# A change to a kernel

A Trainium2 kernel in raw Bass. Each change is traced through the code before it is run; then its result is given, and at the end why.

## The inputs

From the reference program:

~~~python
kernel_name = 'mk_macaron_d1_jaxref_r8_55cd96'
~~~

The reference program's inputs, by name, type and shape:

~~~text
L0_attn_x: float32 [8, 512, 128]
L0_attn_w_qkv: float32 [3072, 128]
L0_attn_w_fproj: float32 [64, 32]
L0_attn_b_fproj: float32 [64]
L0_attn_w_out: float32 [128, 1024]
L0_attn_b_out: float32 [128]
L0_ffn_gate_w: float32 [8, 128]
L0_ffn_we_gate: float32 [8, 128, 128]
L0_ffn_we_up: float32 [8, 128, 128]
L0_ffn_we_down: float32 [8, 128, 128]
L0_ffn_ws_gate: float32 [256, 128]
L0_ffn_ws_up: float32 [256, 128]
L0_ffn_ws_down: float32 [128, 256]
~~~

## The kernel

This version passes the check below. Parts that the changes do not touch are left out, as marked.

~~~python
from contextlib import ExitStack
import concourse.bass as bass
from concourse import mybir
F32 = mybir.dt.float32
F32R = mybir.dt.float32r
BF16 = mybir.dt.bfloat16
I32 = mybir.dt.int32
ALU = mybir.AluOpType
ACT = mybir.ActivationFunctionType
AX = mybir.AxisListType
P = 128
B, T, D = 8, 512, 128
TT = T // P
HEADS, DH = 16, 64
INNER = HEADS * DH
PAIRS = HEADS // 2
NF = 32
E, NSH, TOPK = 8, 2, 2
GROUPS = NSH + E
CAPACITY = -(-5 * B * T * TOPK // (4 * E))
EPS = 1e-5
QSCALE = DH ** -0.5
UNITS = 2 * TT
PARTS = 4
LAG = 3
NP = 4
SPLIT3 = 3
RSQRT_MAGIC = 0x5F3759DF
NEWTON = 3
ROUTE_STEPS = 21
LN_STAGES = 7 + 3 * NEWTON
LN_STEPS = TT + 7 + 2 + 4 * NEWTON + TT - 1
class Steps:
    def __init__(self, eng, sem, base=0):
        self.eng, self.sem, self.base, self.n = eng, sem, base, 0
    def mark(self, ins):
        ins.then_inc(self.sem, 1)
        self.n += 1
    def wait(self):
        self.eng.wait_ge(self.sem, self.base + self.n)
    def link(self, ins):
        self.mark(ins)
        self.wait()
def macaron(nc, x, w_gate_up, w_down, gate_t, w_qk, w_v, w_out, b_out, fproj, bproj,
            rope, fourier, consts, consts_b, sel, out):
    with ExitStack() as ctx:
        def sb(name, shape, dt=F32):
            return ctx.enter_context(nc.sbuf_tensor(name, shape, dt))
        def sem(name):
            return ctx.enter_context(nc.semaphore(name))
        x_tok = sb("x_tok", [P, B, TT, D])
# ... lines 52 to 58 left out
        qk_hi = sb("qk_hi", [P, PAIRS, PARTS, P], F32R)
        qk_lo = sb("qk_lo", [P, PAIRS, PARTS, P], F32R)
        v_hi = sb("v_hi", [P, INNER], F32R)
        v_lo = sb("v_lo", [P, INNER], F32R)
        wo = sb("wo", [P, PAIRS, D])
        bo = sb("bo", [P, 1])
        rope_t = sb("rope_t", [P, 2, T])
        fenc = sb("fenc", [P, 2, T])
        ident = sb("ident", [P, P])
# ... lines 68 to 70 left out
        lower = sb("lower", [P, E, E])
        sel_b = sb("sel_b", [P, E, P], BF16)
        x_hi = sb("x_hi", [P, T], F32R)
        x_lo = sb("x_lo", [P, T], F32R)
        xn = sb("xn", [P, TT, D])
        y_t = xn[:].rearrange("p t d -> p (t d)")
# ... lines 77 to 86 left out
        st_qk = work[:, 0:PAIRS * PARTS * P].rearrange("p (a b n) -> p a b n", a=PAIRS, b=PARTS)
        st_v = work[:, 4096:4096 + INNER]
        st_gu = work[:, 4096 + INNER:4096 + INNER + 2 * GROUPS * P]
        prob = sb("prob", [P, NP, T])
# ... lines 91 to 95 left out
        pair_gt = sb("pair_gt", [P, TT, E, E])
        pair_ge = sb("pair_ge", [P, TT, E, E])
        small = sb("small", [P, 8, TT])
        mask_b = sb("mask_b", [P, TT, E], BF16)
        count_b = sb("count_b", [P, E], BF16)
        count = sb("count", [P, E])
        tile_n = sb("tile_n", [P, E])
        comb3 = sb("comb3", [P, TT, SPLIT3, E], BF16)
# ... lines 104 to 117 left out
        bank = [ctx.enter_context(nc.psum_tensor(f"bank{i}", [P, T], F32)) for i in range(8)]
        in_x, in_ffn, in_att, in_small = sem("in_x"), sem("in_ffn"), sem("in_att"), sem("in_small")
        consts_ready = sem("consts_ready")
        w_hi_ready, w_lo_ready = sem("w_hi_ready"), sem("w_lo_ready")
        fenc_ps, fenc_ready = sem("fenc_ps"), sem("fenc_ready")
        dve_step = {ph: sem(f"dve_step_{ph}") for ph in ("setup", "f1", "att", "f2")}
# ... lines 124 to 129 left out
        def setup_sync(sp):
# ... lines 131 to 139 left out
            sp.dma_start(wo[:].rearrange("p g d -> p (g d)"), w_out).then_inc(in_att, 16)
        def setup_act(act):
# ... lines 142 to 144 left out
            act.dma_start(lower[:].rearrange("p a b -> p (a b)"), consts[1][:, 0:E * E]).then_inc(in_small, 16)
# ... lines 146 to 149 left out
            act.dma_start(bo[:], b_out).then_inc(in_small, 16)
            act.wait_ge(in_small, 11 * 16)
            nc.scalar.activation(gate_hi[:], gate_w[:], ACT.Copy).then_inc(w_hi_ready, 1)
# ... lines 153 to 162 stand in the diff
            nc.scalar.activation(fenc[:, 0, :], fenc[:, 1, :], ACT.Copy, scale=QSCALE).then_inc(fenc_ready, 1)
        def setup_dve(dve):
            nc.vector.memset(ones_b[:], 1.0).then_inc(consts_ready, 1)
            nc.vector.memset(comb_t[:], 0.0).then_inc(consts_ready, 1)
            dve.wait_ge(w_hi_ready, 1)
            nc.vector.tensor_tensor(gate_lo[:], gate_w[:], gate_hi[:], ALU.subtract).then_inc(w_lo_ready, 1)
            dve.wait_ge(w_hi_ready, 2)
            nc.vector.tensor_tensor(gu_lo[:].rearrange("p g n -> p (g n)"), st_gu,
                                    gu_hi[:].rearrange("p g n -> p (g n)"), ALU.subtract).then_inc(w_lo_ready, 1)
# ... lines 172 to 182 stand in the diff
        def norm_stage(steps, n, xb):
            even, odd = stats[:, :, 0:3], stats[:, :, 3:6]
            steps.wait()
            if n == 0:
                for t in range(TT):
                    steps.mark(nc.vector.bn_stats(stats[:, t, :], xb(t)))
            elif n == 1:
                steps.mark(nc.vector.tensor_tensor(mv[:, :, 0], even[:, :, 1], odd[:, :, 1], ALU.add))
                steps.mark(nc.vector.tensor_tensor(mv[:, :, 1], even[:, :, 1], odd[:, :, 1], ALU.subtract))
                steps.mark(nc.vector.tensor_tensor(ve[:], even[:, :, 2], odd[:, :, 2], ALU.add))
            elif n == 2:
                steps.mark(nc.vector.tensor_scalar(mean[:], mv[:, :, 0], 0.5, None, ALU.mult))
                steps.mark(nc.vector.tensor_scalar(rs[:], ve[:], 1.0 / D, EPS, ALU.mult, ALU.add))
                steps.mark(nc.vector.tensor_tensor(nt[:, 0, :], mv[:, :, 1], mv[:, :, 1], ALU.mult))
            elif n == 3:
                steps.mark(nc.vector.scalar_tensor_tensor(ve[:], nt[:, 0, :], 0.25, rs[:], ALU.mult, ALU.add))
            elif n == 4:
                steps.mark(nc.vector.tensor_scalar(rsi[:], ve[:].bitcast(I32), 1, None, ALU.logical_shift_right))
            elif n == 5:
                steps.mark(nc.vector.tensor_scalar(rs[:].bitcast(I32), rsi[:], -1, RSQRT_MAGIC, ALU.mult, ALU.add))
            elif n < LN_STAGES - 1:
                if n % 3 == 0:
                    steps.mark(nc.vector.tensor_tensor(nt[:, 0, :], ve[:], rs[:], ALU.mult))
                    steps.mark(nc.vector.tensor_scalar(nt[:, 2, :], rs[:], -0.5, None, ALU.mult))
                elif n % 3 == 1:
                    steps.mark(nc.vector.tensor_tensor(nt[:, 1, :], nt[:, 0, :], rs[:], ALU.mult))
                else:
                    steps.mark(nc.vector.scalar_tensor_tensor(rs[:], nt[:, 1, :], -3.0, nt[:, 2, :],
                                                              ALU.add, ALU.mult))
            else:
                for t in range(TT):
                    last = nc.vector.tensor_scalar(xn[:, t, :], xb(t), mean[:, t:t + 1], rs[:, t:t + 1],
                                                   ALU.subtract, ALU.mult)
                    if t < TT - 1:
                        steps.mark(last)
                return last
        def layer_norm(steps, xb):
# ... lines 220 to 226 stand in the diff
                "gated", "weight_ps", "hidden", "hid_hi_ready", "hid_lo_ready", "y_ps", "y_copied",
                "yt_ps", "x_done")}
            G, U, C = (bank[0], bank[1]), (bank[2], bank[3]), (bank[4], bank[5])
            Y, M = bank[6], bank[7]
# ... lines 231 to 244 stand in the diff
                with eng.Fori(0, B - 1) as b:
                    for k in range(OPEN, GROUPS):
                        step(b, k, True, True)
                    for k in range(OPEN):
                        step(b + 1, k, True, True)
                for k in range(OPEN, GROUPS):
                    step(B - 1, k, True, False)
# ... lines 252 to 254 left out
            def behind(b, k, lag):
                return (b, k - lag) if k >= lag else (b - 1, k - lag + GROUPS)
            def of_batch(ap, b):
                return ap[:, bass.ds(b & 1, 1), :].rearrange("p a t -> p (a t)")
            def pe(pe):
                def front(b):
                    pe.wait_ge(s["xn_ready"], b + 1)
                    for t in range(TT):
                        ins = nc.tensor.transpose(M[:, t * P:(t + 1) * P], xn[:, t, :], ident[:])
                    ins.then_inc(s["xt_ps"], 1)
# ... lines 265 to 296 left out
                def combine_t(b):
                    pe.wait_ge(s["comb_parts"], b + 1)
                    for t in range(TT):
                        ins = nc.tensor.transpose(M_comb[:, t * P:(t + 1) * P],
                                                  comb3[:, t, :, :].rearrange("p a e -> p (a e)"), ident_b[:])
                    ins.then_inc(s["comb_ps"], 1)
                def weights(b, k, before):
                    e = k - NSH
                    if e == 0:
                        pe.wait_ge(s["comb_ready"], b + 1)
                    if e >= 2 or before:
                        pe.wait_ge(s["hidden"], b * E + max(e - 1, 0))
                    if k == NSH + 1 and before:
                        pe.wait_ge(s["x_done"], b)
                    nc.tensor.matmul(C[k % 2][:], sel_b[:, e, :], comb_t[:],
                                     start=True, stop=True).then_inc(s["weight_ps"], 1)
                def project(b, k, before):
                    pe.wait_ge(s["hid_lo_ready"], group(b, k + 1))
                    if k == 0 and before:
                        pe.wait_ge(s["y_copied"], b)
                    for n, (w, a) in enumerate(((down_hi, hid_hi), (down_lo, hid_hi), (down_hi, hid_lo))):
                        ins = nc.tensor.matmul(Y[:], w[:, k, :], a[:, k % 2, :], start=(k == 0 and n == 0),
                                               stop=(k == GROUPS - 1 and n == 2))
                    ins.then_inc(s["y_ps"], 1)
                def transpose_y(b):
                    pe.wait_ge(s["y_copied"], b)
                    pe.wait_ge(s["hidden"], b * E)
                    for t in range(TT):
# ... lines 325 to 343 stand in the diff
                        if k == GATE_AT:
                            gate(b + 1)
# ... lines 346 to 351 stand in the diff
                    transpose_y(b)
                if tag == "f1":
# ... lines 354 to 359 stand in the diff
                groups(pe, step, end)
            def act(act):
                def x_high(b):
                    act.wait_ge(s["xt_ps"], b + 1)
                    nc.scalar.activation(of_batch(x2_hi, b), M[:], ACT.Copy).then_inc(s["x_hi_ready"], 1)
                def copy_logits(b):
                    act.wait_ge(s["logits_t"], b + 1)
                    nc.scalar.activation(log_t, M[:], ACT.Copy).then_inc(s["logits_copied"], 1)
# ... lines 368 to 370 left out
                def silu(b, k, before):
                    act.wait_ge(s["gu_ps"], group(b, k + 1))
                    if before or k >= 2:
                        act.wait_ge(s["gated"], group(b, k - 1))
                    nc.scalar.activation(act_g[:, k % 2, :], G[k % 2][:], ACT.Silu).then_inc(s["silu"], 1)
                def hidden_high(b, k, before):
                    if k < NSH:
                        act.wait_ge(s["gated"], group(b, k + 1))
                    else:
                        act.wait_ge(s["hidden"], b * E + (k - NSH + 1))
                    if before or k >= 2:
                        act.wait_ge(s["y_ps"], group(b, k - 1))
                    nc.scalar.activation(hid_hi[:, k % 2, :], hid[:, k % 2, :], ACT.Copy)\
                      .then_inc(s["hid_hi_ready"], 1)
                def copy_y(b):
# ... lines 386 to 403 stand in the diff
                x_high(0)
                copy_logits(0)
                exponentials(0)
                if tag == "f2":
                    act.wait_ge(q_split, B * PAIRS)
                    act.wait_ge(k_own_low, B * PAIRS)
                    act.wait_ge(k_far_high, B * PAIRS)
                groups(act, step, end)
            def dve(dve):
                big, small_t = (lambda n: route[:, n]), (lambda n: small[:, n, :])
                per_e = lambda ap: ap.unsqueeze(2).broadcast_to([P, TT, E])
                logits = M[:].rearrange("p (t c) -> p t c", t=TT)[:, :, 0:E]
                before_it = M_log.rearrange("p (t e) -> p t e", e=E)
                def x_low(b):
# ... lines 418 to 477 stand in the diff
                    dve.wait_ge(s["comb_ps"], b + 1)
                    if before:
                        dve.wait_ge(s["weight_ps"], b * E)
                    nc.vector.tensor_copy(comb_t[0:SPLIT3 * E, :], M_comb).then_inc(s["comb_ready"], 1)
                def gated(b, k, before):
                    dve.wait_ge(s["silu"], group(b, k + 1))
                    if k < NSH:
                        if before:
                            dve.wait_ge(s["hid_lo_ready"], group(b, k - 1))
                        dst = hid
                    else:
                        if before or k >= NSH + 2:
                            dve.wait_ge(s["hidden"], b * E + max(k - NSH - 1, 0))
                        dst = prod
                    nc.vector.tensor_tensor(dst[:, k % 2, :], act_g[:, k % 2, :], U[k % 2][:],
                                            ALU.mult).then_inc(s["gated"], 1)
                def weighted(b, k):
                    dve.wait_ge(s["weight_ps"], b * E + (k - NSH + 1))
                    dve.wait_ge(s["gated"], group(b, k + 1))
                    dve.wait_ge(s["hid_lo_ready"], group(b, k - 1))
                    nc.vector.tensor_tensor(hid[:, k % 2, :], prod[:, k % 2, :], C[k % 2][:],
                                            ALU.mult).then_inc(s["hidden"], 1)
                def residual(b):
                    dve.wait_ge(s["yt_ps"], b)
# ... lines 502 to 554 stand in the diff
            def pool(pool):
                def hidden_low(b, k, before):
# ... lines 557 to 559 left out
                    nc.gpsimd.tensor_tensor(hid_lo[:, k % 2, :], hid[:, k % 2, :], hid_hi[:, k % 2, :],
                                            ALU.subtract).then_inc(s["hid_lo_ready"], 1)
# ... lines 562 to 568 left out
                for k in range(2, GROUPS):
                    hidden_low(B - 1, k, True)
            def sync(sp):
                if last:
                    with sp.Fori(0, B) as b:
                        sp.wait_ge(s["x_done"], b + 1)
# ... lines 575 to 581 stand in the diff
                "v_ps", "v_ready", "scores", "maxes", "probs", "pt_ps", "pt_ready", "o_ps",
                "rec_ready", "rec_t_ps", "rec_t_ready", "rec_ps", "rec_copied", "o_ready",
                "y_ps", "y_copied", "yt_ps", "x_done")}
# ... lines 585 to 590 stand in the diff
            OWN = (slice(0, DH), slice(DH, P))
            FAR = (slice(DH, P), slice(0, DH))
            PARTS_AT = {0: (0,), 1: (1,), 2: (2, 3)}
            PART_BANK = (J, R, J, R)
# ... lines 595 to 605 stand in the diff
                with eng.Fori(0, B - 1) as b:
                    for j in range(OPEN, PAIRS):
                        pair(b, j, 2, True)
                    for j in range(OPEN):
                        pair(b + 1, j, 2, True)
                for j in range(OPEN, PAIRS):
                    pair(B - 1, j, 2, False)
# ... lines 613 to 615 left out
            def pe(pe):
                def front(b):
                    pe.wait_ge(s["xn_ready"], b + 1)
                    for t in range(TT):
                        ins = nc.tensor.transpose(J[:, t * P:(t + 1) * P], xn[:, t, :], ident[:])
                    ins.then_inc(s["xt_ps"], 1)
# ... lines 622 to 630 left out
                def values(b, half, t):
                    if t:
                        pe.wait_ge(s["v_ready"], b * (2 * TT) + (half * TT + t))
                    cols = slice(half * T, (half + 1) * T)
# ... lines 635 to 680 left out
                def project_out(b, j):
                    pe.wait_ge(s["o_ready"], b * PAIRS + (j + 1))
# ... lines 683 to 692 stand in the diff
                    batch_before = not (isinstance(b, int) and b == 0)
                    for u in range(UNITS):
                        scores(b, j, u, before == 0)
                        if nxt:
                            if u == 0 and j == PAIRS - 1:
                                pe.wait_ge(s["x_lo_ready"], b + 2)
# ... lines 699 to 721 left out
                        if before == 2 and u == 6:
                            if j == 2 and batch_before:
                                pe.wait_ge(s["x_done"], b)
                            project_out(b, j - 2)
# ... lines 726 to 732 stand in the diff
                        transposes(b, j, u)
                    pe.wait_ge(s["rec_copied"], b * PAIRS + j)
                    transpose_reciprocals(b, j)
                    project_out(b, j - 1)
                    for k in range(TT):
# ... lines 738 to 748 stand in the diff
                    values(0, 0, t)
                pairs(pe, pair, end)
            def act(act):
                def x_high(b):
                    act.wait_ge(s["xt_ps"], b + 1)
                    nc.scalar.activation(x_hi[:], J[:], ACT.Copy).then_inc(s["x_hi_ready"], 1)
# ... lines 755 to 758 left out
                def exponentials(b, j, u, first):
# ... lines 760 to 762 left out
                    nc.scalar.activation(prob[:, u % NP, :], S[u % 2][:], ACT.Exp,
                                         bias=neg_max[:, j % 2, u:u + 1],
                                         accum_out=den[:, j % 2, u:u + 1]).then_inc(s["probs"], 1)
                def move(b, j, u):
                    h, qt = divmod(u, TT)
                    act.wait_ge(s["pt_ps"], unit_of(b, j, u + 1))
                    nc.scalar.activation(pt[:, j % 2, h, :, qt * P:(qt + 1) * P],
                                         PT[u % 2][:].rearrange("p (k q) -> p k q", q=P),
                                         ACT.Copy).then_inc(s["pt_ready"], 1)
                def far_high(b, j):
                    act.wait_ge(s["added"], b * (2 * PAIRS) + (2 * j + 1))
                    for h in range(2):
                        ins = nc.scalar.activation(k_hh[FAR[h], j % 2, h, :], rope_tmp[OWN[h], 2, :], ACT.Copy)
                    ins.then_inc(k_far_high, 1)
                def copy_reciprocals(b, j):
                    act.wait_ge(s["rec_t_ps"], b * PAIRS + (j + 1))
                    nc.scalar.activation(rec_t[0:SPLIT3 * UNITS, :], R_t, ACT.Copy).then_inc(s["rec_t_ready"], 1)
                def spread_reciprocals(b, j, before):
                    act.wait_ge(s["rec_ps"], b * PAIRS + (j + 1))
# ... lines 782 to 790 stand in the diff
                    for u in range(UNITS):
                        exponentials(b, j, u, before == 0)
                        if j in V_PAIR and u in V_AT and (more or j != PAIRS - 1):
                            values(b + 1 if j == PAIRS - 1 else b, V_PAIR[j], V_AT.index(u))
                        if (j, u) == (FRONT_PAIR, FRONT_UNIT) and more:
                            x_high(b + 1)
# ... lines 797 to 803 left out
                            spread_reciprocals(b, j - 1, before)
# ... lines 805 to 820 stand in the diff
                pairs(act, pair, end)
            def dve(dve):
                def x_low(b):
                    dve.wait_ge(s["x_hi_ready"], b + 1)
                    nc.vector.tensor_tensor(x_lo[:], J[:], x_hi[:], ALU.subtract).then_inc(s["x_lo_ready"], 1)
                def rope_part(b, j, i):
                    dve.wait_ge(s["qk_ps"], b * (PAIRS * PARTS) + (j * PARTS + i + 1))
                    nc.vector.tensor_tensor(rope_tmp[:, ORDER[i], :], PART_BANK[i][:], rope_t[:, ORDER[i] % 2, :],
                                            ALU.mult).then_inc(s["roped"], 1)
# ... lines 830 to 876 left out
                    nc.vector.tensor_tensor(xb, Y[:], xb, ALU.add).then_inc(s["x_done"], 1)
                    dve.wait_ge(s["x_done"], b)
                def pair(b, j, before, more):
                    nxt = more or j < PAIRS - 1
                    batch_before = not (isinstance(b, int) and b == 0)
                    for u in range(UNITS):
# ... lines 883 to 893 left out
                        if (j, u) == (FRONT_PAIR, FRONT_UNIT) and more:
                            x_low(b + 1)
                        if j == 2 and u == 2 and batch_before:
                            residual(b)
                        if more and (j, u) in NORM_AT:
# ... lines 899 to 904 stand in the diff
                    for n in range(REC_STEPS):
                        reciprocals(b, j, n)
# ... lines 907 to 916 stand in the diff
                k_far_low(0, 0)
                q_high(0, 0)
                q_low(0, 0)
                for j in range(OPEN):
                    pair(0, j, min(j, 2), True)
                first = steps.n
                per = LN_STEPS + (REC_STEPS - 1 + 4) * PAIRS
                with dve.Fori(0, B - 1) as b:
                    steps = Steps(dve, step_sem, b * per + first)
# ... lines 926 to 934 left out
            def pool(pool):
                def rotate(g, parity):
# ... lines 937 to 940 left out
                    nc.gpsimd.tensor_tensor(tmp(2), tmp(2), tmp(3), ALU.add).then_inc(s["added"], 1)
                    pool.wait_ge(s["roped"], g * PARTS + PARTS)
                    steps.link(nc.gpsimd.tensor_tensor(tmp(1), tmp(1), fenc[:, 0, :], ALU.add))
                    nc.gpsimd.tensor_tensor(tmp(0), tmp(0), tmp(1), ALU.add).then_inc(s["added"], 1)
                    pool.wait_ge(s["added"], g * 2 + 2)
                    pool.wait_ge(s["own_high"], g + 1)
                    steps.link(nc.gpsimd.tensor_tensor(k_ll[OWN[0], parity, 0, :], tmp(2)[OWN[0]],
                                                       k_hh[OWN[0], parity, 0, :], ALU.subtract))
                    nc.gpsimd.tensor_tensor(k_ll[OWN[1], parity, 1, :], tmp(2)[OWN[1]],
                                            k_hh[OWN[1], parity, 1, :], ALU.subtract).then_inc(k_own_low, 1)
                    pool.wait_ge(k_own_low, g + 1)
                pool.wait_ge(fenc_ready, 2)
# ... lines 953 to 962 stand in the diff
            ffn2["sync"](sp)
        @block.scalar
        def _(act):
            setup_act(act)
            ffn1["scalar"](act)
            att["scalar"](act)
# ... lines 969 to 986 left out
def kernel(L0_attn_x, L0_attn_w_qkv, L0_attn_w_fproj, L0_attn_b_fproj, L0_attn_w_out, L0_attn_b_out,
# ... lines 988 to 1014 left out
    ident = np.eye(P, dtype=np.float32)
    lower = np.zeros((P, P), np.float32)
    lower[:, :E * E] = (np.arange(E)[None, :] < np.arange(E)[:, None]).reshape(-1)
    before = np.triu(np.ones((P, P), np.float32), 1)
# ... lines 1019 to 1041 left out
    for name, v in arrays.items():
        v = np.ascontiguousarray(v)
        inputs[f"in_{name}"] = v
        args.append(nc.dram_tensor(f"in_{name}", v.shape, mybir.dt.from_np(v.dtype), kind="ExternalInput").ap())
# ... lines 1046 to 1049 left out
~~~

## The check

Each version is built for the chip and then run in the instruction-level simulator with its race detector on. The run must end, and the outputs must be finite and agree with the reference within bounds. A version can fail by a data race, a semaphore race, a deadlock, NaN or inf, wrong values, a read of memory that it has not written, or a refusal by the build. The simulator fills memory that was never written with NaN and refuses most reads of bytes that still belong to an earlier tile. The race detector takes semaphore waits and drains, with what follows from them, as order. Queue order serves between TensorE's matmuls and transposes, except in the row-tile case below; on another engine it does not order a compute instruction's write after an earlier compute instruction's read, whatever the distance. It also counts as data races, when nothing orders them, two engines on one PSUM bank and 32-partition quadrant, reads included; two matmuls from different row tiles of one tiling mode into one bank and quadrant; and two Pool instructions in which different Q7 cores both read or both write the same 16 partitions, the cores being counted from each operand's start partition. A wait on an engine's compute instruction covers its earlier compute instructions. Most reads of SBUF or PSUM bytes last written under another tensor's name are refused, padding included.

## Change 1, to the kernel above

~~~diff
--- before.py
+++ after.py
@@ -153,10 +153,6 @@
             act.wait_ge(in_ffn, 32)
             nc.scalar.activation(gu_hi[:].rearrange("p g n -> p (g n)"), st_gu, ACT.Copy).then_inc(w_hi_ready, 1)
             nc.scalar.activation(down_hi[:].rearrange("p g n -> p (g n)"), st_down, ACT.Copy).then_inc(w_hi_ready, 1)
-            act.wait_ge(in_att, 48)
-            nc.scalar.activation(qk_hi[:, :, 2:4], st_qk[:, :, 2:4], ACT.Copy)
-            nc.scalar.activation(qk_hi[:, :, 0:2], st_qk[:, :, 0:2], ACT.Copy, scale=QSCALE).then_inc(w_hi_ready, 1)
-            nc.scalar.activation(v_hi[:], st_v, ACT.Copy).then_inc(w_hi_ready, 1)
             act.wait_ge(fenc_ps, 1)
             nc.scalar.activation(fenc[:, 1, :], bank[7][:], ACT.Identity, bias=bproj_s[:, 0:1]).then_inc(fenc_ready, 1)
             act.wait_ge(fenc_ready, 1)
@@ -172,11 +168,6 @@
             dve.wait_ge(w_hi_ready, 3)
             nc.vector.tensor_tensor(down_lo[:].rearrange("p g n -> p (g n)"), st_down,
                                     down_hi[:].rearrange("p g n -> p (g n)"), ALU.subtract).then_inc(w_lo_ready, 1)
-            dve.wait_ge(w_hi_ready, 5)
-            nc.vector.tensor_tensor(qk_lo[:, :, 2:4], st_qk[:, :, 2:4], qk_hi[:, :, 2:4], ALU.subtract)
-            nc.vector.scalar_tensor_tensor(qk_lo[:, :, 0:2], st_qk[:, :, 0:2], QSCALE, qk_hi[:, :, 0:2],
-                                           ALU.mult, ALU.subtract).then_inc(w_lo_ready, 1)
-            nc.vector.tensor_tensor(v_lo[:], st_v, v_hi[:], ALU.subtract).then_inc(w_lo_ready, 1)
         def setup_pe(pe):
             pe.wait_ge(in_small, 11 * 16)
             nc.tensor.matmul(bank[7][:], fproj_s, fourier_s, start=True, stop=True).then_inc(fenc_ps, 1)
@@ -220,7 +211,7 @@
             for n in range(LN_STAGES):
                 last = norm_stage(steps, n, xb)
             return last
-        def ffn(tag, last):
+        def ffn(tag, last, follow=None):
             s = {n: sem(f"{tag}_{n}") for n in (
                 "xn_ready", "xt_ps", "x_hi_ready", "x_lo_ready", "logits_t", "logits_copied", "logits",
                 "shifted", "exps", "masks", "pos", "comb_parts", "comb_ps", "comb_ready", "gu_ps", "silu",
@@ -231,14 +222,15 @@
             YT = C[1]
             M_log = M[:, 0:TT * E]
             M_comb = M[0:SPLIT3 * E, 0:T // 2].bitcast(BF16)
-            step_sem = dve_step[tag]
+            step_sem, route_sem = dve_step[tag], sem(f"{tag}_route_step")
             x2_hi, x2_lo = q_st[:, 0], q_st[:, 1]
             y_f, log_t = rope_tmp[:, 0, :], rope_tmp[:, 1, :]
-            OPEN = 5
-            NORM_AT = {k: range(4 * (k - 1), 4 * k) for k in range(1, 5)}
-            ROUTE_NEXT_AT = {7: range(0, 2), 8: range(2, 7), 9: range(7, 12)}
-            ROUTE_AT = {0: range(12, 15), 1: range(15, 20)}
-            FRONT_AT, GATE_AT, LOGITS_AT, POSITIONS_AT, COMBINE_AT = 5, 6, 7, 0, 2
+            OPEN = 4
+            NORM_EARLY_AT = {6: range(0, 1), 7: range(1, 6), 8: range(6, 8), 9: range(8, 10)}
+            NORM_AT = {0: range(10, 13), 1: range(13, 15), 2: range(15, 16)}
+            ROUTE_EARLY_AT = {7: range(0, 2), 8: range(2, 6), 9: range(6, 10)}
+            ROUTE_AT = {0: range(10, 15), 1: range(15, 20)}
+            FRONT_AT, GATE_AT, LOGITS_AT, EXP_AT, POSITIONS_AT, COMBINE_AT = 5, 6, 7, 8, 1, 3
             def groups(eng, step, end):
                 for k in range(OPEN):
                     step(0, k, False, True)
@@ -325,19 +317,21 @@
                         ins = nc.tensor.transpose(YT[:, t * P:(t + 1) * P], y_f[:, t * P:(t + 1) * P], ident[:])
                     ins.then_inc(s["yt_ps"], 1)
                 def step(b, k, before, more):
+                    if k < 2 and before:
+                        weights(b - 1, GROUPS + k - 2, before)
+                    if k - 2 >= NSH:
+                        weights(b, k - 2, before)
                     gate_up(b, k, before)
+                    if k == COMBINE_AT:
+                        combine_t(b)
                     if before or k >= 3:
                         project(*behind(b, k, 3), before)
-                    if k == 0 and before:
-                        weights(b - 1, GROUPS - 1, before)
-                    if k - 1 >= NSH:
-                        weights(b, k - 1, before)
                     if k == POSITIONS_AT:
                         positions(b)
-                    if k == COMBINE_AT:
-                        combine_t(b)
                     if k == 3 and before:
                         transpose_y(b)
+                    if follow and not more:
+                        follow["tensor"](pe, k)
                     if more:
                         if k == FRONT_AT:
                             front(b + 1)
@@ -346,6 +340,7 @@
                         if k == LOGITS_AT:
                             turn_logits(b + 1)
                 def end(b):
+                    weights(b - 1, GROUPS - 2, True)
                     weights(b - 1, GROUPS - 1, True)
                     for k in range(3):
                         project(*behind(b, k, 3), True)
@@ -354,6 +349,8 @@
                     pe.wait_ge(fenc_ready, 1)
                     pe.wait_ge(consts_ready, 2)
                     pe.wait_ge(w_lo_ready, 3)
+                else:
+                    pe.wait_ge(att["x_done"], B)
                 front(0)
                 gate(0)
                 turn_logits(0)
@@ -386,18 +383,20 @@
                     act.wait_ge(s["y_ps"], b * GROUPS)
                     nc.scalar.activation(y_f, Y[:], ACT.Copy, scale=0.5).then_inc(s["y_copied"], 1)
                 def step(b, k, before, more):
-                    if k == 3 and before:
+                    silu(b, k, before)
+                    if k == 2 and before:
                         copy_y(b)
-                    silu(b, k, before)
-                    if before or k >= 1:
-                        hidden_high(*behind(b, k, 1), before)
                     if more:
                         if k == FRONT_AT:
                             x_high(b + 1)
                         if k == GATE_AT:
                             copy_logits(b + 1)
-                        if k == LOGITS_AT:
+                        if k == EXP_AT:
                             exponentials(b + 1)
+                    if before or k >= 1:
+                        hidden_high(*behind(b, k, 1), before)
+                    if follow and not more:
+                        follow["scalar"](act, k)
                 def end(b):
                     hidden_high(b - 1, GROUPS - 1, True)
                     copy_y(b)
@@ -418,60 +417,60 @@
                     dve.wait_ge(s["x_hi_ready"], b + 1)
                     nc.vector.tensor_tensor(of_batch(x2_lo, b), M[:], of_batch(x2_hi, b),
                                             ALU.subtract).then_inc(s["x_lo_ready"], 1)
-                def route_stage(steps, n, b):
+                def route_stage(n, b):
                     tt, ts = nc.vector.tensor_tensor, nc.vector.tensor_scalar
-                    steps.wait()
+                    routed.wait()
                     if n == 0:
                         dve.wait_ge(s["logits"], b + 1)
-                        steps.mark(nc.vector.tensor_reduce(small_t(0), logits, AX.X, ALU.max))
+                        routed.mark(nc.vector.tensor_reduce(small_t(0), logits, AX.X, ALU.max))
                     elif n == 1:
                         tt(big(0), logits, per_e(small_t(0)), ALU.subtract).then_inc(s["shifted"], 1)
                     elif n == 2:
                         dve.wait_ge(s["exps"], b + 1)
-                        steps.mark(nc.vector.tensor_reduce(small_t(1), big(1), AX.X, ALU.add))
+                        routed.mark(nc.vector.tensor_reduce(small_t(1), big(1), AX.X, ALU.add))
                     elif n == 3:
-                        steps.mark(nc.vector.reciprocal(small_t(2), small_t(1)))
+                        routed.mark(nc.vector.reciprocal(small_t(2), small_t(1)))
                     elif n == 4:
-                        steps.mark(tt(big(2), big(1), per_e(small_t(2)), ALU.mult))
+                        routed.mark(tt(big(2), big(1), per_e(small_t(2)), ALU.mult))
                     elif n == 5:
                         other = big(2).unsqueeze(2).broadcast_to([P, TT, E, E])
                         own = big(2).unsqueeze(3).broadcast_to([P, TT, E, E])
-                        steps.mark(tt(pair_gt[:], other, own, ALU.is_gt))
-                        steps.mark(tt(pair_ge[:], other, own, ALU.is_ge))
+                        routed.mark(tt(pair_gt[:], other, own, ALU.is_gt))
+                        routed.mark(tt(pair_ge[:], other, own, ALU.is_ge))
                     elif n == 6:
-                        steps.mark(tt(pair_ge[:], pair_ge[:], lower[:].unsqueeze(1).broadcast_to([P, TT, E, E]),
+                        routed.mark(tt(pair_ge[:], pair_ge[:], lower[:].unsqueeze(1).broadcast_to([P, TT, E, E]),
                                       ALU.mult))
                     elif n == 7:
-                        steps.mark(tt(pair_gt[:], pair_gt[:], pair_ge[:], ALU.max))
+                        routed.mark(tt(pair_gt[:], pair_gt[:], pair_ge[:], ALU.max))
                     elif n == 8:
-                        steps.mark(nc.vector.tensor_reduce(big(3), pair_gt[:], AX.X, ALU.add))
+                        routed.mark(nc.vector.tensor_reduce(big(3), pair_gt[:], AX.X, ALU.add))
                     elif n == 9:
                         ts(mask_b[:], big(3), float(TOPK), None, ALU.is_lt).then_inc(s["masks"], 1)
                     elif n == 10:
                         dve.wait_ge(s["masks"], b + 1)
-                        steps.mark(tt(big(4), big(2), mask_b[:], ALU.mult))
-                        steps.mark(nc.vector.tensor_reduce(tile_n[:], mask_b[:].rearrange("p t e -> p e t"),
+                        routed.mark(tt(big(4), big(2), mask_b[:], ALU.mult))
+                        routed.mark(nc.vector.tensor_reduce(tile_n[:], mask_b[:].rearrange("p t e -> p e t"),
                                                            AX.X, ALU.add))
                     elif n == 11:
-                        steps.mark(nc.vector.tensor_reduce(small_t(3), big(4), AX.X, ALU.add))
+                        routed.mark(nc.vector.tensor_reduce(small_t(3), big(4), AX.X, ALU.add))
                     elif n == 12:
-                        steps.mark(ts(small_t(4), small_t(3), 1e-20, None, ALU.add))
+                        routed.mark(ts(small_t(4), small_t(3), 1e-20, None, ALU.add))
                     elif n == 13:
-                        steps.mark(nc.vector.reciprocal(small_t(5), small_t(4)))
+                        routed.mark(nc.vector.reciprocal(small_t(5), small_t(4)))
                     elif n == 14:
-                        steps.mark(tt(big(5), big(4), per_e(small_t(5)), ALU.mult))
+                        routed.mark(tt(big(5), big(4), per_e(small_t(5)), ALU.mult))
                     elif n == 15:
                         dve.wait_ge(s["pos"], b + 1)
-                        steps.mark(nc.vector.scalar_tensor_tensor(big(6), before_it, float(CAPACITY), big(5),
+                        routed.mark(nc.vector.scalar_tensor_tensor(big(6), before_it, float(CAPACITY), big(5),
                                                                   ALU.is_lt, ALU.mult))
-                        steps.mark(tt(count[:], count[:], tile_n[:], ALU.add))
+                        routed.mark(tt(count[:], count[:], tile_n[:], ALU.add))
                     elif n == 16:
-                        steps.mark(nc.vector.tensor_copy(comb3[:, :, 0, :], big(6)))
-                        steps.mark(nc.vector.tensor_copy(count_b[:], count[:]))
+                        routed.mark(nc.vector.tensor_copy(comb3[:, :, 0, :], big(6)))
+                        routed.mark(nc.vector.tensor_copy(count_b[:], count[:]))
                     elif n == 17:
-                        steps.mark(tt(big(7), big(6), comb3[:, :, 0, :], ALU.subtract))
+                        routed.mark(tt(big(7), big(6), comb3[:, :, 0, :], ALU.subtract))
                     elif n == 18:
-                        steps.mark(nc.vector.tensor_copy(comb3[:, :, 1, :], big(7)))
+                        routed.mark(nc.vector.tensor_copy(comb3[:, :, 1, :], big(7)))
                     else:
                         tt(comb3[:, :, 2, :], big(7), comb3[:, :, 1, :], ALU.subtract).then_inc(s["comb_parts"], 1)
                 def combine_ready(b, before):
@@ -502,53 +501,60 @@
                     xb = x_tok[:, bass.ds(b - 1, 1), :, :].rearrange("p a t d -> p (a t d)")
                     nc.vector.tensor_tensor(xb, YT[:], xb, ALU.add).then_inc(s["x_done"], 1)
                     dve.wait_ge(s["x_done"], b)
+                def norm_and_route(norms, b_norm, routes, b_route):
+                    for n in range(max(len(norms), len(routes))):
+                        if n < len(routes):
+                            route_stage(routes[n], b_route)
+                        if n < len(norms):
+                            ins = norm_stage(steps, norms[n], x_tile(b_norm & (B - 1)))
+                            if ins is not None:
+                                ins.then_inc(s["xn_ready"], 1)
                 def step(b, k, before, more):
-                    if k == 4 and before:
+                    if k == 3 and before:
                         residual(b)
+                    gated(b, k, before)
                     if k == 0 and before:
                         weighted(b - 1, GROUPS - 1)
-                    gated(b, k, before)
-                    for n in ROUTE_AT.get(k, ()):
-                        route_stage(steps, n, b)
-                    for n in NORM_AT.get(k, ()):
-                        ins = norm_stage(steps, n, x_tile((b + 1) & (B - 1)))
-                        if ins is not None:
-                            ins.then_inc(s["xn_ready"], 1)
-                    if k == COMBINE_AT:
-                        combine_ready(b, before)
                     if k - 1 >= NSH:
                         weighted(b, k - 1)
                     if more:
                         if k == FRONT_AT:
                             x_low(b + 1)
-                        for n in ROUTE_NEXT_AT.get(k, ()):
-                            route_stage(steps, n, b + 1)
+                        norm_and_route(NORM_EARLY_AT.get(k, ()), b + 2, ROUTE_EARLY_AT.get(k, ()), b + 1)
+                        norm_and_route(NORM_AT.get(k, ()), b + 1, ROUTE_AT.get(k, ()), b)
+                    if k == COMBINE_AT - 1:
+                        combine_ready(b, before)
+                    if follow and not more:
+                        follow["vector"](dve, k)
                 def end(b):
                     weighted(b - 1, GROUPS - 1)
                     residual(b)
+                steps, routed = Steps(dve, step_sem), Steps(dve, route_sem)
+                routed.mark(nc.vector.memset(count[:], 0.0))
+                routed.mark(nc.vector.memset(count_b[:], 0.0))
                 if tag == "f1":
                     dve.wait_ge(in_x, 16)
-                steps = Steps(dve, step_sem)
-                steps.mark(nc.vector.memset(count[:], 0.0))
-                steps.mark(nc.vector.memset(count_b[:], 0.0))
-                layer_norm(steps, lambda t: x_tok[:, 0, t, :]).then_inc(s["xn_ready"], 1)
+                    layer_norm(steps, lambda t: x_tok[:, 0, t, :]).then_inc(s["xn_ready"], 1)
+                else:
+                    steps.n = LN_STEPS
                 x_low(0)
-                for k in ROUTE_NEXT_AT:
-                    for n in ROUTE_NEXT_AT[k]:
-                        route_stage(steps, n, 0)
                 if tag == "f1":
                     dve.wait_ge(in_x, 16 * B)
+                for k in NORM_EARLY_AT:
+                    norm_and_route(NORM_EARLY_AT[k], 1, (), 0)
+                for k in ROUTE_EARLY_AT:
+                    norm_and_route((), 1, ROUTE_EARLY_AT[k], 0)
                 for k in range(OPEN):
                     step(0, k, False, True)
-                first, per = steps.n, LN_STEPS + ROUTE_STEPS
+                first, first_routed = steps.n, routed.n
                 with dve.Fori(0, B - 1) as b:
-                    steps = Steps(dve, step_sem, b * per + first)
+                    steps = Steps(dve, step_sem, b * LN_STEPS + first)
+                    routed = Steps(dve, route_sem, b * ROUTE_STEPS + first_routed)
                     for k in range(OPEN, GROUPS):
                         step(b, k, True, True)
                     for k in range(OPEN):
                         step(b + 1, k, True, True)
-                    assert steps.n == per, (steps.n, per)
-                steps = Steps(dve, step_sem, (B - 1) * per + first)
+                    assert (steps.n, routed.n) == (LN_STEPS, ROUTE_STEPS), (steps.n, routed.n)
                 for k in range(OPEN, GROUPS):
                     step(B - 1, k, True, False)
                 end(B)
@@ -575,7 +581,14 @@
                         sp.dma_start(out[bass.ds(b, 1)].rearrange("a (t p) d -> p (a t) d", p=P),
                                      x_tok[:, bass.ds(b, 1)].rearrange("p a t d -> p (a t) d")).then_inc(stored, 16)
                     sp.wait_ge(stored, 16 * B)
-            return dict(tensor=pe, scalar=act, vector=dve, gpsimd=pool, sync=sync)
+            early_steps = []
+            def early_norm(dve, n):
+                if n == 0:
+                    early_steps.append(Steps(dve, step_sem))
+                ins = norm_stage(early_steps[0], n, lambda t: x_tok[:, 0, t, :])
+                if ins is not None:
+                    ins.then_inc(s["xn_ready"], 1)
+            return dict(tensor=pe, scalar=act, vector=dve, gpsimd=pool, sync=sync, early_norm=early_norm, x_done=s["x_done"])
         def attention():
             s = {n: sem(f"att_{n}") for n in (
                 "xn_ready", "xt_ps", "x_hi_ready", "x_lo_ready", "qk_ps", "roped", "added", "own_high",
@@ -585,6 +598,7 @@
             S, PT = (bank[0], bank[1]), (bank[2], bank[3])
             O, R, J, Y = bank[4], bank[5], bank[6], bank[7]
             R_t = R[0:SPLIT3 * UNITS, 0:P // 2].bitcast(BF16)
+            y_end = prob[:, 0, :]
             rec_t = comb_t[:, 0:P]
             step_sem, pool_step = dve_step["att"], sem("pool_step")
             ORDER = (2, 3, 0, 1)
@@ -595,11 +609,56 @@
             PV_AT = {3: 0, 4: 1, 5: 2, 7: 3}
             V_AT = (3, 4, 5, 6)
             V_PAIR = {PAIRS - 1: 0, 2: 1}
+            OPEN_AT = 4
             OPEN = 3
             FRONT_PAIR, FRONT_UNIT = PAIRS - 2, 4
             NORM_AT = [(j, u) for j in range(OPEN, FRONT_PAIR) for u in (1, 3, 5, 6, 7)] + [(FRONT_PAIR, 1)]
             REC_STEPS = 5
             nothing = lambda b, j: None
+            W_ALL = 3 + PAIRS + 2
+            CHUNKS = {4 + i: ((2 * i, 2 * i + 1) if 2 * i < PAIRS + 2 else ()) for i in range(6)}
+            EARLY_NORM = {4: range(0, 6), 5: range(6, 11), 6: range(11, 15), 7: range(15, 16)}
+            EARLY_FRONT = 8
+            early_steps = []
+            def early_pe(pe, k):
+                if k == EARLY_FRONT:
+                    pe.wait_ge(s["xn_ready"], 1)
+                    for t in range(TT):
+                        ins = nc.tensor.transpose(Y[:, t * P:(t + 1) * P], xn[:, t, :], ident[:])
+                    ins.then_inc(s["xt_ps"], 1)
+            def early_act(act, k):
+                act.wait_ge(in_att, 48)
+                for c in CHUNKS[k]:
+                    if c < PAIRS:
+                        nc.scalar.activation(qk_hi[:, c, 2:4], st_qk[:, c, 2:4], ACT.Copy).then_inc(w_hi_ready, 1)
+                        nc.scalar.activation(qk_hi[:, c, 0:2], st_qk[:, c, 0:2], ACT.Copy,
+                                             scale=QSCALE).then_inc(w_hi_ready, 1)
+                    else:
+                        cols = slice((c - PAIRS) * T, (c - PAIRS + 1) * T)
+                        nc.scalar.activation(v_hi[:, cols], st_v[:, cols], ACT.Copy).then_inc(w_hi_ready, 2)
+                if k == EARLY_FRONT:
+                    act.wait_ge(s["xt_ps"], 1)
+                    nc.scalar.activation(x_hi[:], Y[:], ACT.Copy).then_inc(s["x_hi_ready"], 1)
+            def early_dve(dve, k):
+                if k == OPEN_AT:
+                    early_steps.append(Steps(dve, step_sem))
+                for n in EARLY_NORM.get(k, ()):
+                    ins = norm_stage(early_steps[0], n, lambda t: x_tok[:, 0, t, :])
+                    if ins is not None:
+                        ins.then_inc(s["xn_ready"], 1)
+                for c in CHUNKS[k]:
+                    dve.wait_ge(w_hi_ready, 3 + 2 * (c + 1))
+                    if c < PAIRS:
+                        nc.vector.tensor_tensor(qk_lo[:, c, 2:4], st_qk[:, c, 2:4], qk_hi[:, c, 2:4], ALU.subtract)
+                        nc.vector.scalar_tensor_tensor(qk_lo[:, c, 0:2], st_qk[:, c, 0:2], QSCALE, qk_hi[:, c, 0:2],
+                                                       ALU.mult, ALU.subtract).then_inc(w_lo_ready, 1)
+                    else:
+                        cols = slice((c - PAIRS) * T, (c - PAIRS + 1) * T)
+                        nc.vector.tensor_tensor(v_lo[:, cols], st_v[:, cols], v_hi[:, cols],
+                                                ALU.subtract).then_inc(w_lo_ready, 1)
+                if k == EARLY_FRONT:
+                    dve.wait_ge(s["x_hi_ready"], 1)
+                    nc.vector.tensor_tensor(x_lo[:], Y[:], x_hi[:], ALU.subtract).then_inc(s["x_lo_ready"], 1)
             def pairs(eng, pair, end):
                 for j in range(OPEN):
                     pair(0, j, min(j, 2), True)
@@ -683,10 +742,10 @@
                     j = j % PAIRS
                     nc.tensor.matmul(Y[:], wo[:, j, :], o_t[:, j % 2, :], start=(j == 0),
                                      stop=(j == PAIRS - 1)).then_inc(s["y_ps"], 1)
-                def transpose_y(b):
+                def transpose_y(b, y):
                     pe.wait_ge(s["y_copied"], b)
                     for t in range(TT):
-                        ins = nc.tensor.transpose(Y[:, t * P:(t + 1) * P], y_t[:, t * P:(t + 1) * P], ident[:])
+                        ins = nc.tensor.transpose(Y[:, t * P:(t + 1) * P], y[:, t * P:(t + 1) * P], ident[:])
                     ins.then_inc(s["yt_ps"], 1)
                 def pair(b, j, before, more):
                     nxt = more or j < PAIRS - 1
@@ -726,7 +785,7 @@
                         if before and u == 6:
                             reciprocals(b, j - 1)
                         if j == 2 and u == 1 and batch_before:
-                            transpose_y(b)
+                            transpose_y(b, y_t)
                 def end(b):
                     j = PAIRS - 1
                     for u in range(UNITS - LAG, UNITS):
@@ -738,11 +797,12 @@
                         apply_v(b, j, k)
                     reciprocals(b, j)
                     project_out(b, j)
-                    transpose_y(b + 1)
-                pe.wait_ge(w_lo_ready, 5)
-                front(0)
+                    transpose_y(b + 1, y_end)
+                pe.wait_ge(w_lo_ready, W_ALL)
                 pe.wait_ge(s["x_lo_ready"], 1)
                 for i in range(PARTS):
+                    if i == 1:
+                        pe.wait_ge(ffn1["x_done"], B)
                     project(0, 0, i)
                 roped(0, 0, 2)
                 for t in range(TT):
@@ -782,9 +842,9 @@
                     if before == 2:
                         act.wait_ge(s["o_ready"], b * PAIRS + j)
                     nc.scalar.activation(rec_all[:], R[:], ACT.Copy).then_inc(s["rec_copied"], 1)
-                def copy_y(b):
+                def copy_y(b, to):
                     act.wait_ge(s["y_ps"], b * PAIRS)
-                    nc.scalar.activation(y_t, Y[:], ACT.Identity, bias=bo[:, 0:1]).then_inc(s["y_copied"], 1)
+                    nc.scalar.activation(to, Y[:], ACT.Identity, bias=bo[:, 0:1]).then_inc(s["y_copied"], 1)
                 def pair(b, j, before, more):
                     nxt = more or j < PAIRS - 1
                     batch_before = not (isinstance(b, int) and b == 0)
@@ -805,16 +865,15 @@
                         if nxt and u == 3:
                             far_high(b, j + 1)
                         if j == 1 and u == 7 and batch_before:
-                            copy_y(b)
+                            copy_y(b, y_t)
                 def end(b):
                     j = PAIRS - 1
                     for u in range(UNITS - LAG, UNITS):
                         move(b, j, u)
                     copy_reciprocals(b, j)
                     spread_reciprocals(b, j, 2)
-                    copy_y(b + 1)
-                x_high(0)
-                act.wait_ge(w_lo_ready, 5)
+                    copy_y(b + 1, y_end)
+                act.wait_ge(w_lo_ready, W_ALL)
                 far_high(0, 0)
                 for t in range(TT):
                     values(0, 0, t)
@@ -899,6 +958,8 @@
                             ins = norm_stage(steps, NORM_AT.index((j, u)), x_tile(b + 1))
                             if ins is not None:
                                 ins.then_inc(s["xn_ready"], 1)
+                        if not more and (j, u) in NORM_AT:
+                            ffn2["early_norm"](dve, NORM_AT.index((j, u)))
                 def end(b):
                     j = PAIRS - 1
                     normalise(b, j - 1)
@@ -907,10 +968,8 @@
                     normalise(b, j)
                     residual(b + 1)
                 assert len(NORM_AT) == LN_STAGES
-                steps = Steps(dve, step_sem)
-                layer_norm(steps, lambda t: x_tok[:, 0, t, :]).then_inc(s["xn_ready"], 1)
-                x_low(0)
-                dve.wait_ge(w_lo_ready, 5)
+                steps = early_steps[0]
+                dve.wait_ge(w_lo_ready, W_ALL)
                 for i in range(PARTS):
                     rope_part(0, 0, i)
                 k_own_high(0, 0)
@@ -953,10 +1012,12 @@
                 with pool.Fori(0, B * PAIRS // 2) as two:
                     rotate(two * 2, 0)
                     rotate(two * 2 + 1, 1)
-            return dict(tensor=pe, scalar=act, vector=dve, gpsimd=pool)
+            return dict(tensor=pe, scalar=act, vector=dve, gpsimd=pool, x_done=s["x_done"],
+                        early=dict(tensor=early_pe, scalar=early_act, vector=early_dve))
         def x_tile(b):
             return lambda t: x_tok[:, bass.ds(b, 1), t, :].rearrange("p a d -> p (a d)")
-        ffn1, att, ffn2 = ffn("f1", False), attention(), ffn("f2", True)
+        att = attention()
+        ffn1, ffn2 = ffn("f1", False, follow=att["early"]), ffn("f2", True)
         @block.sync
         def _(sp):
             setup_sync(sp)
~~~

### Trace

1. Hunks in order.
- Setup ACT/DVE: the qk/v splits leave; `w_hi_ready` and `w_lo_ready` now end setup at 3 each.
- `ffn`: gains `follow`, a route semaphore, OPEN=4 and new schedule tables.
- PE step: `weights` lags 2 and comes before `gate_up`; `combine_t` moves to k=3.
- f2 PE: a wait on att `x_done`.
- ACT step: `copy_y` at k=2, exponentials at k=8.
- DVE: `routed` counter, `norm_and_route`, residual at k=3, norm of b+2 begun early; f2 starts at `steps.n = LN_STEPS`.
- `early_norm` and attention's `early_*`: qk/v chunks, norm, and the first transpose in bank 7.
- Attention: `y_end = prob[:, 0, :]`, W_ALL=13, a wait on `ffn1["x_done"]`, no own first norm.

2. Counts. CHUNKS gives k=4..8 two chunks each (0..9) and k=9 none. ACT adds 2 per chunk: two +1 for qk, one +2 for v. After chunk c, `w_hi_ready` is 3+2(c+1), as DVE waits. DVE adds 1 each, so 3+10=13=W_ALL. The +2 is on a compute instruction; the Trainium skill gives compute semaphores steps of 1 as a key constraint, while the code's `then_inc` takes a value. A small build risk remains open.

3. Step sums. Norm marks: 4+3+3+1+1+1, then 3×4, then 3, which is 28. LN_STEPS is 4+7+2+12+3=28. Route marks: stages 0 to 8 give 9, stages 10 to 18 give 12, total 21=ROUTE_STEPS. One Fori trip holds k=6..9 and then k=0..2, so every stage runs once. The asserts hold, and `steps.n = LN_STEPS` in f2 matches the 28 marks made by `early_norm`.

4. Does the later `weights` deadlock with DVE? DVE step 8 runs `weighted(b,7)`, needing PE step 9's `weights(b,7)`. That waits for hidden 4 in the batch, i.e. groups 2..5, done by DVE step 6. PE step 8 needs gated(6) and `project(b,5)`, whose hidden value came at DVE step 6. At the wrap, DVE step 9 needs PE step 0 `weights(b-1,8)` (hidden 5, groups 2..6), and DVE step 0 needs `weights(b-1,9)` at PE step 1 (hidden 6). PE step 0 `project(b-1,7)` needs hidden_high(7), from ACT step 8. No cycle. In `end`, groups 8 and 9 are issued before the last projects.

5. Does `combine_ready` at DVE step 2 block PE step 3? PE's `gate_up(b,3)` has gated(b,1), and `combine_t` waits for `comb_parts`, from DVE step 1. It precedes `project`, so `comb_ps` arrives. At DVE step 3 residual comes before gated(3); PE's `project(b,0)` needs hid_lo(b,0), from gated(b,0), and y_copied from ACT step 2. ACT there needs `project(b-1,9)`, PE step 2. It closes.

6. Bank 7 in the FFN. `xn_ready` now rises at DVE step 2 before `combine_ready` reads M_comb. Could `front(b+1)` overwrite it? Front is at PE step 5, and PE step 4's `weights(b,2)` first does `pe.wait_ge(s["comb_ready"], b + 1)`. Positions at step 1 wait in unprinted lines, but mask stage 9 runs after the logits reads, and those lines are unchanged.

7. Front chain for b+1. ACT step 5 x_high needs PE step 5; DVE step 5 runs weighted(4), then x_low; PE step 6 issues weights(4) before gate. Copy_logits at ACT step 6 feeds PE step 7. Stages 0 and 1 run at DVE step 7, exponentials at ACT step 8 before hidden_high(7), stage 2 at DVE step 8. No cycle.

8. C banks. Weights for group k waits for the read of group k-2. `transpose_y` into bank 5 waits for hidden b·E, and `weights(b,3)` for x_done b. WAR closed. `gated(b,0)` now comes before `weighted(b-1,9)`, but they write hid[0] and hid[1]; gated(b,1) waits for hid_lo through (b-1,9).

9. Wrapped norms. At b=6, `b + 2` gives batch 8&7=0, finished at b=7, k=2: a harmless extra xn. The early norm then restarts with wait 0. Could its stage 2 overwrite `mean` and `rs` under the extra stage 15? Stage 1 waits on the early bn_stats marks, and that wait covers earlier DVE instructions. Before that, stage 0 writes only stats, whose readers were waited for earlier. `x_tok[:, 0]` was settled by residual(1) and its own wait.

10. Early front. At PE k=8 the last batch's transposes write bank 7, which M_comb left at comb_ready, waited for at PE step 4. `xn_ready` comes from DVE step 7, whose weighted(6) needs PE step 8's `weights` ahead of the front. ACT x_hi waits for xt_ps; DVE x_lo waits for x_hi_ready, so their reads of bank 7 are ordered. DVE step 8's weighted(7) needs PE step 9, reached after the front without waiting for x_lo. Good.

11. Attention entry. Project part 0 uses J=bank 6, f1's Y; its last reader is copy_y, and PE's `transpose_y(B)` waits for y_copied B. Part 1 uses bank 5, YT: `pe.wait_ge(ffn1["x_done"], B)` stands before it and covers all DVE reads of f1, hence silu's too. The closures look up `ffn1`, `att` and `ffn2` only when called, after assignment.

12. Attention exit. In the last batch `early_norm` writes xn at pair 6, while y_t for batch 6 was finished by residual at pair 2. The final y goes to prob slot 0: ACT has waited through `move` for every pt_ps, so PE's transposes of unit 4 are done. Written and read under the name prob, F32. PE in f2 waits for att x_done B before bank 7, Y's last read.

13. Do the staged weights survive f1? `st_qk` and `st_v` lie in `work`, now live until f1's k=8. What else is viewed in `work` stands in left-out lines. The printed f1 buffers q_st, rope_tmp, prod, hid and act_g have no printed definition placing them there. This stays the chief uncertainty. No printed line shows an overwrite.

14. Weighing. No printed fault appears. The riskiest new access is the early transpose into bank 7 during f1, closed by the comb_ready wait in `weights(b,2)` and by xn_ready. An unseen alias of `work` would give wrong values or a race; the +2 increment is a lesser risk. The forecast is a pass.

Verdict before the run: it passes the check (chance of passing: 76 in 100).

### Result

The version passed the check.

## Why change 1 passed

A near version failed with a data race:

~~~text
PsumBankConflict: PSUM bank conflict (core 0): DVE READ(bank5) and the earlier PE WRITE(bank5) both use PSUM bank 5, partitions 0-31, and nothing orders them: the earlier instruction is PE instruction #987 and engine DVE is only synchronized with PE instructions through #981.
Prior Instruction I-4448 :  PE Matmult out=[dt.float32@bank5_set:[[512, 128], [1, 512]]] in=[dt.float32r@x_lo_set:[[512, 128], [1, 512]], dt.float32r@qk_hi_set+384:[[4096, 128], [1, 128]]] start_tensor_calc=False stop_tensor_calc=True tile_size=(128, 128) tile_position=(0, 0)  update:S[att_qk_ps]++1
[cut]
~~~

From that version to this one:

~~~diff
--- before.py
+++ after.py
@@ -350,4 +350,6 @@
                     pe.wait_ge(consts_ready, 2)
                     pe.wait_ge(w_lo_ready, 3)
+                else:
+                    pe.wait_ge(att["x_done"], B)
                 front(0)
                 gate(0)
@@ -587,5 +589,5 @@
                 if ins is not None:
                     ins.then_inc(s["xn_ready"], 1)
-            return dict(tensor=pe, scalar=act, vector=dve, gpsimd=pool, sync=sync, early_norm=early_norm)
+            return dict(tensor=pe, scalar=act, vector=dve, gpsimd=pool, sync=sync, early_norm=early_norm, x_done=s["x_done"])
         def attention():
             s = {n: sem(f"att_{n}") for n in (
@@ -800,4 +802,6 @@
                 pe.wait_ge(s["x_lo_ready"], 1)
                 for i in range(PARTS):
+                    if i == 1:
+                        pe.wait_ge(ffn1["x_done"], B)
                     project(0, 0, i)
                 roped(0, 0, 2)
@@ -1009,5 +1013,5 @@
                     rotate(two * 2, 0)
                     rotate(two * 2 + 1, 1)
-            return dict(tensor=pe, scalar=act, vector=dve, gpsimd=pool,
+            return dict(tensor=pe, scalar=act, vector=dve, gpsimd=pool, x_done=s["x_done"],
                         early=dict(tensor=early_pe, scalar=early_act, vector=early_dve))
         def x_tile(b):
~~~

The most fragile place is the PE's entry into attention. Its first products no longer wait for a norm after f1, because `x_lo_ready` 1 and the last `w_lo_ready` increments (W_ALL = 13) already come at k=8 of f1's last batch. f1's final `residual(B)` comes later and still reads `YT`, which is bank 5 through `C[1]`. In attention, part i=0 goes to J, bank 6, and part i=1 to R, bank 5. So the PE could write bank 5 while the DVE had yet to read `YT`.

The line that closes this is `pe.wait_ge(ffn1["x_done"], B)` at `i == 1`, with `x_done` now returned by `ffn`. `residual` runs for b = 1 to 8, so `x_done` reaches 8 = B. No cycle follows, since `residual(B)` needs only earlier PE work.

The near version lacked that wait; it also lacked f2's `pe.wait_ge(att["x_done"], B)`, which the message does not concern. Its message names a PE matmul of `x_lo` with `qk_hi_set+384` that increments `att_qk_ps`. Offset 384 is 3 × 128, part 3, which is `ORDER[1]`, hence i=1 and bank 5. The message does not name the DVE reader; it is likely `residual(B)` of f1.

The rule comes from the check's text and the message: two engines on one PSUM bank and 32-partition quadrant need an order. The Trainium skill's PSUM page calls the same overlap a hardware error. A chip run: not run.

The trace in hindsight. The forecast was right. Step 11 decided it: it found bank 5 as f1's `YT` and the `ffn1["x_done"]` wait ahead of part 1, the same place the near version failed. Step 14 ranked the early transpose into bank 7 as the riskiest, while the failure shown lies in bank 5.

Steps 5 and 6 leaned on left-out lines (`gate_up`, `positions`), and step 13 on the unprinted views of `work`. The result settles, for this simulator run, the open doubts about the staged weights in `work` and about the build accepting `then_inc(w_hi_ready, 2)`.

To carry over. When the first matmuls of a phase are moved ahead of the previous phase's end, check for each PSUM bank they write that the PE waits for the old phase's last read of that bank, not merely for its own inputs.
